# A change to a kernel

A Trainium2 kernel in raw Bass. Each change is traced through the code before it is run; then its result is given, and at the end why.

## The inputs

From the reference program:

~~~python
kernel_name = 'mk_dlrm_tower_d1_rec_r8_4579c4'
~~~

The reference program's inputs, by name, type and shape:

~~~text
dense_ctx: float32 [512, 16]
ids: int32 [512, 32]
tbl_0: float32 [12500, 256]
tbl_1: float32 [1250, 256]
tbl_2: float32 [1000, 256]
tbl_3: float32 [12500, 256]
tbl_4: float32 [1250, 256]
tbl_5: float32 [1000, 256]
tbl_6: float32 [12500, 256]
tbl_7: float32 [1250, 256]
tbl_8: float32 [1250, 256]
tbl_9: float32 [1000, 256]
tbl_10: float32 [1250, 256]
tbl_11: float32 [1250, 256]
tbl_12: float32 [1250, 256]
tbl_13: float32 [1000, 256]
tbl_14: float32 [1000, 256]
tbl_15: float32 [1250, 256]
tbl_16: float32 [1250, 256]
tbl_17: float32 [12500, 256]
tbl_18: float32 [12500, 256]
tbl_19: float32 [12500, 256]
tbl_20: float32 [1000, 256]
tbl_21: float32 [1000, 256]
tbl_22: float32 [1000, 256]
tbl_23: float32 [1250, 256]
tbl_24: float32 [1000, 256]
tbl_25: float32 [1250, 256]
tbl_26: float32 [1000, 256]
tbl_27: float32 [1250, 256]
tbl_28: float32 [1250, 256]
tbl_29: float32 [1000, 256]
tbl_30: float32 [1250, 256]
tbl_31: float32 [1000, 256]
W_top1: float32 [512, 512]
b_top1: float32 [512]
W_top2: float32 [512, 256]
b_top2: float32 [256]
W_top3: float32 [256, 1]
~~~

## The kernel

This version passes the check below.

~~~python
import concourse.bass as bass
from concourse import mybir
from contextlib import ExitStack
FIELDS = 32
DIM = 256
BATCH = 512
CONTEXT = 16
HIDDEN1 = 512
HIDDEN2 = 256
P = 128
LANES = P // FIELDS
HALVES = DIM // P
BLOCK = P
GROUPS = BLOCK // LANES
BLOCKS = BATCH // BLOCK
PAIR = 2
PAIRS = GROUPS // PAIR
QUAD = 4
QUADS = GROUPS // QUAD
PER_QUAD = QUAD // PAIR
OCTET = 8
OCTETS = GROUPS // OCTET
PER_OCTET = OCTET // PAIR
COLS = FIELDS // (P // FIELDS)
N1 = HIDDEN1 // P
N2 = HIDDEN2 // P
SPLIT_BUFS = 4
REFILL = GROUPS // 2
PART = LANES * OCTET
PARTS = P // PART
FOLDED_BEFORE = {PER_OCTET * (q + 2): q for q in range(OCTETS - 2)}
NARROW = HIDDEN1 // 2
W1_LOADS = 4
def dlrm_tower(nc, ids, tables, context_t, w1, w1c, b1, w2, b2, w3, out):
    fp32 = mybir.dt.float32
    int32 = mybir.dt.int32
    ALU = mybir.AluOpType
    ACT = mybir.ActivationFunctionType
    ctx = ExitStack()
    with ctx:
        def sb(name, shape, dt=fp32):
            return ctx.enter_context(nc.sbuf_tensor(name, shape, dt))
        def ps(name, shape):
            return ctx.enter_context(nc.psum_tensor(name, shape, fp32))
        def sem(name):
            return ctx.enter_context(nc.semaphore(name))
        ids_sb = sb("ids_sb", [P, 1 + BLOCKS * GROUPS], int32)
        rows_now = [sb(f"rows_now{half}", [P, REFILL], int32) for half in range(2)]
        ident = sb("ident", [P, P])
        emb = sb("emb", [P, GROUPS, DIM])
        split = sb("split", [P, SPLIT_BUFS, PAIR, HALVES, 2, P], mybir.dt.float32r)
        halved = sb("halved", [P, 2, QUAD, FIELDS])
        z = sb("z", [P, COLS, BLOCK])
        w1_sb = sb("w1_sb", [P, COLS, HIDDEN1])
        w1c_sb = sb("w1c_sb", [CONTEXT, HIDDEN1])
        w2_sb = sb("w2_sb", [P, N1, HIDDEN2])
        w3_sb = sb("w3_sb", [P, N2])
        b1_sb = sb("b1_sb", [P, N1])
        b2_sb = sb("b2_sb", [P, N2])
        context_sb = sb("context_sb", [CONTEXT, BATCH])
        fold = sb("fold", [P, PART])
        parts = [sb(f"parts{i}", [P, NARROW]) for i in range(2)]
        h1 = sb("h1", [P, N1, BLOCK])
        h2 = sb("h2", [P, N2, BLOCK])
        y = sb("y", [1, BATCH])
        turned_ps = [ps("turned_ps0", [P, PAIR, HALVES, P]), ps("turned_ps1", [P, PAIR, HALVES, P])]
        dots_ps = [ps(f"dots_ps{i}", [P, QUAD, 2, P]) for i in range(2)]
        tail_ps = [ps(f"tail_ps{i}", [P, 512]) for i in range(2)]
        h1_ps = [dots_ps[0][:, 0, 0, :], dots_ps[0][:, QUAD // 2, 0, :],
                 tail_ps[0][:, 0:BLOCK], tail_ps[1][:, 0:BLOCK]]
        h2_ps = [dots_ps[1][:, 0, 0, :], dots_ps[1][:, QUAD // 2, 0, :]]
        y_ps = tail_ps[0][0:1, BLOCK:2 * BLOCK]
        parts_ps = [tail_ps[i][:, 0:NARROW] for i in range(2)]
        folded_ps = [dots_ps[0][:, (n // 2) * (QUAD // 2) + n % 2, 0, 0:PART] for n in range(N1)]
        ids_in = sem("ids_in")
        refilled = [sem("refilled0"), sem("refilled1")]
        ident_zero = sem("ident_zero")
        ident_set = sem("ident_set")
        gathered = [sem(f"gathered{s}") for s in range(GROUPS)]
        w1_in = sem("w1_in")
        w1c_in = sem("w1c_in")
        w2_in = sem("w2_in")
        w3_in = sem("w3_in")
        b1_in = sem("b1_in")
        b2_in = sem("b2_in")
        context_in = sem("context_in")
        transposed = sem("transposed")
        rounded = sem("rounded")
        rest_set = sem("rest_set")
        dotted = sem("dotted")
        halved_set = sem("halved_set")
        z_set = sem("z_set")
        h1_done = sem("h1_done")
        h1_dve = sem("h1_dve")
        h1_act = sem("h1_act")
        h2_done = sem("h2_done")
        h2_dve = sem("h2_dve")
        h2_act = sem("h2_act")
        y_done = sem("y_done")
        fold_set = sem("fold_set")
        parts_done = sem("parts_done")
        parts_dve = sem("parts_dve")
        parts_act = sem("parts_act")
        folded = sem("folded")
        folded_dve = sem("folded_dve")
        folded_act = sem("folded_act")
        y_copied = sem("y_copied")
        stored = sem("stored")
        block = ctx.enter_context(nc.Block())
        @block.sync
        def _(sp):
            sp.dma_start(ids_sb[:, :], ids).then_inc(ids_in, 16)
            sp.dma_start(b1_sb[:, :], b1).then_inc(b1_in, 16)
            sp.dma_start(b2_sb[:, :], b2).then_inc(b2_in, 16)
            sp.dma_start(w3_sb[:, :], w3).then_inc(w3_in, 16)
            sp.dma_start(context_sb[:, :], context_t).then_inc(context_in, 16)
            sp.dma_start(w1c_sb[:, :], w1c).then_inc(w1c_in, 16)
            for i in range(W1_LOADS):
                sp.wait_ge(gathered[PAIR * (i + 1)], 16)
                planes = slice(i * COLS // W1_LOADS, (i + 1) * COLS // W1_LOADS)
                sp.dma_start(w1_sb[:, planes, :], w1[:, planes, :]).then_inc(w1_in, 16)
            sp.wait_ge(gathered[PAIR * (W1_LOADS + 1)], 16)
            sp.dma_start(w2_sb[:, :, :], w2.rearrange("(k p) m -> p k m", p=P)).then_inc(w2_in, 16)
            sp.wait_ge(y_copied, BLOCKS)
            sp.dma_start(out, y[:, :]).then_inc(stored, 16)
            sp.wait_ge(stored, 16)
        @block.gpsimd
        def _(pool):
            def gather(s):
                pool.indirect_dma_start(
                    emb[:, s, :], None, tables,
                    bass.IndirectOffsetOnAxis(ap=rows_now[s // REFILL][:, s % REFILL:s % REFILL + 1], axis=0),
                ).then_inc(gathered[s], 16)
            pool.memset(ident[:, :], 0.0).then_inc(ident_zero, 1)
            pool.wait_ge(ident_zero, 1)
            pool.affine_select(out=ident[:, :], in_=ident[:, :], compare_op=ALU.not_equal, fill=1.0,
                               base=0, pattern=[[-1, P]], channel_multiplier=1).then_inc(ident_set, 1)
            for s in range(GROUPS):
                if s % REFILL == 0:
                    pool.wait_ge(refilled[s // REFILL], 1)
                gather(s)
            with pool.Fori(1, BLOCKS) as t:
                for s in range(GROUPS):
                    if s % REFILL == 0:
                        pool.wait_ge(refilled[s // REFILL], t + 1)
                    if s % PAIR == 0:
                        pool.wait_ge(transposed, PAIRS * t + (s // PAIR + 1 - PAIRS))
                    if s % PAIR == 0:
                        pool.nop(nofuse=True)
                    gather(s)
        @block.tensor
        def _(pe):
            def transposes(k, t):
                for g in range(PAIR):
                    pe.wait_ge(gathered[PAIR * k + g], 16 * t + 16)
                    if g == 0 and k >= 2:
                        pe.wait_ge(rest_set, PAIRS * t + (k - 1))
                    for h in range(HALVES):
                        last = nc.tensor.transpose(turned_ps[k % 2][:, g, h, :],
                                                   emb[:, PAIR * k + g, h * P:(h + 1) * P], ident[:, :])
                last.then_inc(transposed, 1)
            def dots(k, t):
                q, first = divmod(PAIR * k, QUAD)
                pe.wait_ge(rest_set, PAIRS * t + (k + 1))
                if first == 0 and q >= 2:
                    pe.wait_ge(z_set, QUADS * t + (q - 1))
                for g in range(PAIR):
                    for h in range(HALVES):
                        parts_of_x = split[:, k % SPLIT_BUFS, g, h, :, :]
                        last = nc.tensor.matmul(dots_ps[q % 2][:, first + g, :, :], parts_of_x[:, 0, :],
                                                parts_of_x, start=(h == 0), stop=(h == HALVES - 1))
                last.then_inc(dotted, 1)
            def first_layer(t):
                pe.wait_ge(w1_in, 16 * W1_LOADS)
                pe.wait_ge(w1c_in, 16)
                pe.wait_ge(context_in, 16)
                pe.wait_ge(z_set, QUADS * t + (QUADS - 1))
                for n in range(N1):
                    nc.tensor.matmul(h1_ps[n], w1c_sb[:, n * P:(n + 1) * P],
                                     context_sb[:, bass.ds(t * BLOCK, BLOCK)], start=True, stop=False)
                pe.wait_ge(z_set, QUADS * t + QUADS)
                for n in range(N1):
                    for j in range(COLS):
                        last = nc.tensor.matmul(h1_ps[n], w1_sb[:, j, n * P:(n + 1) * P], z[:, j, :],
                                                start=False, stop=(j == COLS - 1))
                    last.then_inc(h1_done, 1)
                pe.wait_ge(h1_dve, t + 1)
                pe.wait_ge(h1_act, t + 1)
            def octet_parts(q, t):
                pe.wait_ge(z_set, QUADS * t + (QUADS // OCTETS) * (q + 1))
                if q:
                    pe.wait_ge(parts_dve, q)
                    pe.wait_ge(parts_act, q)
                for i in range(2):
                    for jj in range(COLS // PARTS):
                        for c in range(PARTS):
                            j = c * (COLS // PARTS) + jj
                            last = nc.tensor.matmul(parts_ps[i][c * PART:(c + 1) * PART, :],
                                                    z[:, j, q * PART:(q + 1) * PART],
                                                    w1_sb[:, j, i * NARROW:(i + 1) * NARROW],
                                                    start=(jj == 0), stop=(jj == COLS // PARTS - 1))
                    last.then_inc(parts_done, 1)
            def octet_fold(q, t):
                pe.wait_ge(fold_set, 1)
                pe.wait_ge(z_set, QUADS * t + min(QUADS // OCTETS * (q + 1) + 1, QUADS))
                at = t * BLOCK + q * PART
                for n in range(N1):
                    i, first = divmod(n * P, NARROW)
                    nc.tensor.matmul(folded_ps[n], w1c_sb[:, n * P:(n + 1) * P], context_sb[:, at:at + PART],
                                     start=True, stop=False)
                    if first == 0:
                        pe.wait_ge((parts_dve, parts_act)[i], q + 1)
                    last = nc.tensor.matmul(folded_ps[n], parts[i][:, first:first + P], fold[:, :],
                                            start=False, stop=True)
                    if first + P == NARROW:
                        last.then_inc(folded, 1)
            def next_layers(t):
                pe.wait_ge(w2_in, 16)
                for m in range(N2):
                    for n in range(N1):
                        last = nc.tensor.matmul(h2_ps[m], w2_sb[:, n, m * P:(m + 1) * P], h1[:, n, :],
                                                start=(n == 0), stop=(n == N1 - 1))
                    last.then_inc(h2_done, 1)
                pe.wait_ge(w3_in, 16)
                for m in range(N2):
                    pe.wait_ge((h2_dve, h2_act)[m], t + 1)
                    last = nc.tensor.matmul(y_ps, w3_sb[:, m:m + 1], h2[:, m, :],
                                            start=(m == 0), stop=(m == N2 - 1))
                last.then_inc(y_done, 1)
            pe.wait_ge(ident_set, 1)
            with pe.Fori(0, BLOCKS - 1) as t:
                for k in range(PAIRS):
                    transposes(k, t)
                    if k:
                        dots(k - 1, t)
                dots(PAIRS - 1, t)
                first_layer(t)
                next_layers(t)
            t = BLOCKS - 1
            for k in range(PAIRS):
                transposes(k, t)
                if k:
                    if k - 1 in FOLDED_BEFORE:
                        pe.wait_ge(folded_dve, FOLDED_BEFORE[k - 1] + 1)
                        pe.wait_ge(folded_act, FOLDED_BEFORE[k - 1] + 1)
                    dots(k - 1, t)
                q, step = divmod(k - PER_OCTET, PER_OCTET)
                if q >= 0 and step == 1:
                    octet_parts(q, t)
                if q >= 0 and step == 3:
                    octet_fold(q, t)
            dots(PAIRS - 1, t)
            octet_parts(OCTETS - 1, t)
            octet_fold(OCTETS - 1, t)
            pe.wait_ge(folded_dve, OCTETS)
            pe.wait_ge(folded_act, OCTETS)
            next_layers(t)
        def samples(t):
            return slice(t * BLOCK, (t + 1) * BLOCK) if isinstance(t, int) else bass.ds(t * BLOCK, BLOCK)
        def octet_step(k, copy_parts, relu_folded):
            q, step = divmod(k - PER_OCTET, PER_OCTET)
            if q >= 0 and step == 2:
                copy_parts(q)
            if q >= 1 and step == 0:
                relu_folded(q - 1)
        @block.vector
        def _(dve):
            def refill(half, at):
                nc.vector.tensor_scalar(rows_now[half][:, :], ids_sb[:, at], ids_sb[:, 0:1], None,
                                        ALU.add).then_inc(refilled[half], 1)
            def spread(q):
                octet, place = divmod(q * QUAD, OCTET)
                for lane in range(LANES):
                    first = octet * PART + lane * OCTET + place
                    for c in range(P // FIELDS):
                        at = lane * FIELDS + c * COLS
                        rows_of = slice(lane * FIELDS, (lane + 1) * FIELDS)
                        dst = z[c * FIELDS:(c + 1) * FIELDS, :, first:first + QUAD]
                        last = nc.vector.tensor_tensor(dst.rearrange("p j g -> p g j"),
                                                       dots_ps[q % 2][rows_of, :, 1, at:at + COLS],
                                                       halved[rows_of, q % 2, :, c * COLS:(c + 1) * COLS], ALU.add)
                last.then_inc(z_set, 1)
            def relu(dst, src, bias):
                return nc.vector.tensor_scalar(dst, src, bias, 0.0, ALU.add, ALU.max)
            def copy_parts(q):
                dve.wait_ge(parts_done, 2 * q + 1)
                nc.vector.tensor_copy(parts[0][:, :], parts_ps[0]).then_inc(parts_dve, 1)
            def relu_folded(q):
                dve.wait_ge(folded, 2 * q + 1)
                for n in range(N1 // 2):
                    last = relu(h1[:, n, q * PART:(q + 1) * PART], folded_ps[n], b1_sb[:, n:n + 1])
                last.then_inc(folded_dve, 1)
            def block_of(t, last):
                for k in range(PAIRS + 1):
                    if k == PAIRS // 2 + 1 and not last:
                        refill(0, bass.ds(t * GROUPS + (1 + GROUPS), REFILL))
                    if k == PAIRS and not last:
                        refill(1, bass.ds(t * GROUPS + (1 + GROUPS + REFILL), REFILL))
                    if last:
                        octet_step(k, copy_parts, relu_folded)
                    if k < PAIRS:
                        dve.wait_ge(rounded, PAIRS * t + (k + 1))
                        parts_of_x = split[:, k % SPLIT_BUFS, :, :, :, :]
                        nc.vector.tensor_tensor(parts_of_x[:, :, :, 1, :], turned_ps[k % 2][:, :, :, :],
                                                parts_of_x[:, :, :, 0, :].bitcast(fp32),
                                                ALU.subtract).then_inc(rest_set, 1)
                    if k % PER_QUAD == 0 and k:
                        dve.wait_ge(halved_set, QUADS * t + k // PER_QUAD)
                        spread(k // PER_QUAD - 1)
                if last:
                    copy_parts(OCTETS - 1)
                    relu_folded(OCTETS - 1)
                else:
                    for n in range(N1 // 2):
                        dve.wait_ge(h1_done, N1 * t + (n + 1))
                        done = relu(h1[:, n, :], h1_ps[n], b1_sb[:, n:n + 1])
                    done.then_inc(h1_dve, 1)
                dve.wait_ge(h2_done, N2 * t + 1)
                relu(h2[:, 0, :], h2_ps[0], b2_sb[:, 0:1]).then_inc(h2_dve, 1)
                dve.wait_ge(y_done, t + 1)
                nc.vector.tensor_copy(y[:, samples(t)], y_ps).then_inc(y_copied, 1)
            dve.wait_ge(ids_in, 16)
            refill(0, slice(1, 1 + REFILL))
            refill(1, slice(1 + REFILL, 1 + GROUPS))
            dve.wait_ge(ident_set, 1)
            nc.vector.tensor_reduce(fold[:, :], ident[:, :].rearrange("p (c s) -> p s c", c=PARTS),
                                    mybir.AxisListType.X, ALU.add).then_inc(fold_set, 1)
            dve.wait_ge(b1_in, 16)
            dve.wait_ge(b2_in, 16)
            with dve.Fori(0, BLOCKS - 1) as t:
                block_of(t, False)
            block_of(BLOCKS - 1, True)
        @block.scalar
        def _(act):
            def relu(dst, src, bias):
                return nc.scalar.activation(dst, src, ACT.Relu, bias=bias)
            def copy_parts(q):
                act.wait_ge(parts_done, 2 * q + 2)
                nc.scalar.copy(parts[1][:, :], parts_ps[1]).then_inc(parts_act, 1)
            def relu_folded(q):
                act.wait_ge(folded, 2 * q + 2)
                for n in range(N1 // 2, N1):
                    last = relu(h1[:, n, q * PART:(q + 1) * PART], folded_ps[n], b1_sb[:, n:n + 1])
                last.then_inc(folded_act, 1)
            def halve(q, t):
                act.wait_ge(dotted, PAIRS * t + PER_QUAD * (q + 1))
                if q >= 2:
                    act.wait_ge(z_set, QUADS * t + (q - 1))
                for lane in range(LANES):
                    of_lane = slice(lane * FIELDS, (lane + 1) * FIELDS)
                    last = nc.scalar.activation(halved[of_lane, q % 2, :, :], dots_ps[q % 2][of_lane, :, 0, of_lane],
                                                ACT.Copy, scale=0.5)
                last.then_inc(halved_set, 1)
            def block_of(t, last):
                for k in range(PAIRS + 1):
                    if last:
                        octet_step(k, copy_parts, relu_folded)
                    if k < PAIRS:
                        act.wait_ge(transposed, PAIRS * t + (k + 1))
                        if k >= SPLIT_BUFS:
                            act.wait_ge(dotted, PAIRS * t + (k - SPLIT_BUFS + 1))
                        nc.scalar.copy(split[:, k % SPLIT_BUFS, :, :, 0, :], turned_ps[k % 2][:, :, :, :])\
                            .then_inc(rounded, 1)
                    if k % PER_QUAD == 0 and k:
                        halve(k // PER_QUAD - 1, t)
                if last:
                    copy_parts(OCTETS - 1)
                    relu_folded(OCTETS - 1)
                else:
                    for n in range(N1 // 2, N1):
                        act.wait_ge(h1_done, N1 * t + (n + 1))
                        done = relu(h1[:, n, :], h1_ps[n], b1_sb[:, n:n + 1])
                    done.then_inc(h1_act, 1)
                act.wait_ge(h2_done, N2 * t + 2)
                relu(h2[:, 1, :], h2_ps[1], b2_sb[:, 1:2]).then_inc(h2_act, 1)
            act.wait_ge(b1_in, 16)
            act.wait_ge(b2_in, 16)
            with act.Fori(0, BLOCKS - 1) as t:
                block_of(t, False)
            block_of(BLOCKS - 1, True)
def _pair_rows():
    import numpy as np
    at = -np.ones((P, COLS), np.int64)
    i, j = np.triu_indices(FIELDS, k=1)
    at[(j // COLS) * FIELDS + i, j % COLS] = np.arange(len(i))
    at[(i // COLS) * FIELDS + j, i % COLS] = np.arange(len(i))
    return at
def kernel(**inputs):
    import numpy as np
    import concourse.bacc as bacc
    from concourse.bass_utils import run_bass_kernel_spmd
    tables = [np.asarray(inputs[f"tbl_{f}"]) for f in range(FIELDS)]
    first_row = np.concatenate([[0], np.cumsum([t.shape[0] for t in tables])[:-1]]).astype(np.int32)
    ids = np.asarray(inputs["ids"]).reshape(BLOCKS, OCTETS, LANES, OCTET, FIELDS)
    w1 = np.asarray(inputs["W_top1"])
    at = _pair_rows()
    w1_planes = np.zeros((P, COLS, HIDDEN1), w1.dtype)
    w1_planes[at >= 0] = w1[at[at >= 0]]
    arrays = {
        "ids": np.concatenate([np.tile(first_row, LANES).reshape(P, 1),
                               ids.transpose(2, 4, 0, 1, 3).reshape(P, BLOCKS * GROUPS)], axis=1),
        "tables": np.concatenate(tables, axis=0),
        "context_t": np.ascontiguousarray(np.asarray(inputs["dense_ctx"]).T),
        "w1": w1_planes,
        "w1c": np.ascontiguousarray(w1[-CONTEXT:]),
        "b1": np.ascontiguousarray(np.asarray(inputs["b_top1"]).reshape(N1, P).T),
        "w2": np.asarray(inputs["W_top2"]),
        "b2": np.ascontiguousarray(np.asarray(inputs["b_top2"]).reshape(N2, P).T),
        "w3": np.ascontiguousarray(np.asarray(inputs["W_top3"]).reshape(N2, P).T),
    }
    nc = bacc.Bacc("TRN2", target_bir_lowering=False, num_devices=1)
    args = [nc.dram_tensor(name, a.shape, mybir.dt.from_np(a.dtype), kind="ExternalInput").ap()
            for name, a in arrays.items()]
    out = nc.dram_tensor("y_out", (1, BATCH), mybir.dt.float32, kind="ExternalOutput").ap()
    dlrm_tower(nc, *args, out)
    r = run_bass_kernel_spmd(nc, [arrays], core_ids=[0])
    return r.results[0]["y_out"].reshape(BATCH, 1)
~~~

## The check

Each version is built for the chip and then run in the instruction-level simulator with its race detector on. The run must end, and the outputs must be finite and agree with the reference within bounds. A version can fail by a data race, a semaphore race, a deadlock, NaN or inf, wrong values, a read of memory that it has not written, or a refusal by the build. The simulator fills memory that was never written with NaN and refuses most reads of bytes that still belong to an earlier tile. The race detector takes semaphore waits and drains, with what follows from them, as order. Queue order serves between TensorE's matmuls and transposes, except in the row-tile case below; on another engine it does not order a compute instruction's write after an earlier compute instruction's read, whatever the distance. It also counts as data races, when nothing orders them, two engines on one PSUM bank and 32-partition quadrant, reads included; two matmuls from different row tiles of one tiling mode into one bank and quadrant; and two Pool instructions in which different Q7 cores both read or both write the same 16 partitions, the cores being counted from each operand's start partition. A wait on an engine's compute instruction covers its earlier compute instructions. Most reads of SBUF or PSUM bytes last written under another tensor's name are refused, padding included.

## Change 1, to the kernel above

~~~diff
--- before.py
+++ after.py
@@ -28,7 +28,6 @@
 REFILL = GROUPS // 2
 PART = LANES * OCTET
 PARTS = P // PART
-FOLDED_BEFORE = {PER_OCTET * (q + 2): q for q in range(OCTETS - 2)}
 NARROW = HIDDEN1 // 2
 W1_LOADS = 4
 def dlrm_tower(nc, ids, tables, context_t, w1, w1c, b1, w2, b2, w3, out):
@@ -51,6 +50,7 @@
         split = sb("split", [P, SPLIT_BUFS, PAIR, HALVES, 2, P], mybir.dt.float32r)
         halved = sb("halved", [P, 2, QUAD, FIELDS])
         z = sb("z", [P, COLS, BLOCK])
+        z_before = sb("z_before", [P, COLS, BLOCK])
         w1_sb = sb("w1_sb", [P, COLS, HIDDEN1])
         w1c_sb = sb("w1c_sb", [CONTEXT, HIDDEN1])
         w2_sb = sb("w2_sb", [P, N1, HIDDEN2])
@@ -66,9 +66,8 @@
         turned_ps = [ps("turned_ps0", [P, PAIR, HALVES, P]), ps("turned_ps1", [P, PAIR, HALVES, P])]
         dots_ps = [ps(f"dots_ps{i}", [P, QUAD, 2, P]) for i in range(2)]
         tail_ps = [ps(f"tail_ps{i}", [P, 512]) for i in range(2)]
-        h1_ps = [dots_ps[0][:, 0, 0, :], dots_ps[0][:, QUAD // 2, 0, :],
-                 tail_ps[0][:, 0:BLOCK], tail_ps[1][:, 0:BLOCK]]
-        h2_ps = [dots_ps[1][:, 0, 0, :], dots_ps[1][:, QUAD // 2, 0, :]]
+        h1_ps = [tail_ps[n % 2][:, 0:BLOCK] for n in range(N1)]
+        h2_ps = [tail_ps[m][:, 0:BLOCK] for m in range(N2)]
         y_ps = tail_ps[0][0:1, BLOCK:2 * BLOCK]
         parts_ps = [tail_ps[i][:, 0:NARROW] for i in range(2)]
         folded_ps = [dots_ps[0][:, (n // 2) * (QUAD // 2) + n % 2, 0, 0:PART] for n in range(N1)]
@@ -90,6 +89,7 @@
         dotted = sem("dotted")
         halved_set = sem("halved_set")
         z_set = sem("z_set")
+        z_moved = sem("z_moved")
         h1_done = sem("h1_done")
         h1_dve = sem("h1_dve")
         h1_act = sem("h1_act")
@@ -148,6 +148,11 @@
                     if s % PAIR == 0:
                         pool.nop(nofuse=True)
                     gather(s)
+        def relu_step(k, last):
+            n, rest = (k - 3, 0) if last else divmod(k - 4, 2)
+            return n if 0 <= n < N1 and rest == 0 else None
+        def samples(t):
+            return slice(t * BLOCK, (t + 1) * BLOCK) if isinstance(t, int) else bass.ds(t * BLOCK, BLOCK)
         @block.tensor
         def _(pe):
             def transposes(k, t):
@@ -156,9 +161,9 @@
                     if g == 0 and k >= 2:
                         pe.wait_ge(rest_set, PAIRS * t + (k - 1))
                     for h in range(HALVES):
-                        last = nc.tensor.transpose(turned_ps[k % 2][:, g, h, :],
+                        done = nc.tensor.transpose(turned_ps[k % 2][:, g, h, :],
                                                    emb[:, PAIR * k + g, h * P:(h + 1) * P], ident[:, :])
-                last.then_inc(transposed, 1)
+                done.then_inc(transposed, 1)
             def dots(k, t):
                 q, first = divmod(PAIR * k, QUAD)
                 pe.wait_ge(rest_set, PAIRS * t + (k + 1))
@@ -167,42 +172,69 @@
                 for g in range(PAIR):
                     for h in range(HALVES):
                         parts_of_x = split[:, k % SPLIT_BUFS, g, h, :, :]
-                        last = nc.tensor.matmul(dots_ps[q % 2][:, first + g, :, :], parts_of_x[:, 0, :],
+                        done = nc.tensor.matmul(dots_ps[q % 2][:, first + g, :, :], parts_of_x[:, 0, :],
                                                 parts_of_x, start=(h == 0), stop=(h == HALVES - 1))
-                last.then_inc(dotted, 1)
-            def first_layer(t):
-                pe.wait_ge(w1_in, 16 * W1_LOADS)
-                pe.wait_ge(w1c_in, 16)
-                pe.wait_ge(context_in, 16)
-                pe.wait_ge(z_set, QUADS * t + (QUADS - 1))
+                done.then_inc(dotted, 1)
+            def first_layer(n, terms, before):
+                if n == 0 and 0 in terms:
+                    pe.wait_ge(z_moved, before + 1)
+                    pe.wait_ge(w1c_in, 16)
+                    pe.wait_ge(w1_in, 16 * W1_LOADS)
+                    pe.wait_ge(context_in, 16)
+                if n >= 2 and 0 in terms:
+                    pe.wait_ge((h1_dve, h1_act)[n % 2], N1 // 2 * before + n // 2)
+                for term in terms:
+                    if term < COLS:
+                        nc.tensor.matmul(h1_ps[n], w1_sb[:, term, n * P:(n + 1) * P], z_before[:, term, :],
+                                         start=(term == 0), stop=False)
+                    else:
+                        nc.tensor.matmul(h1_ps[n], w1c_sb[:, n * P:(n + 1) * P], context_sb[:, samples(before)],
+                                         start=False, stop=True).then_inc(h1_done, 1)
+            def second_layer(m):
+                pe.wait_ge(w2_in, 16)
                 for n in range(N1):
-                    nc.tensor.matmul(h1_ps[n], w1c_sb[:, n * P:(n + 1) * P],
-                                     context_sb[:, bass.ds(t * BLOCK, BLOCK)], start=True, stop=False)
-                pe.wait_ge(z_set, QUADS * t + QUADS)
-                for n in range(N1):
-                    for j in range(COLS):
-                        last = nc.tensor.matmul(h1_ps[n], w1_sb[:, j, n * P:(n + 1) * P], z[:, j, :],
-                                                start=False, stop=(j == COLS - 1))
-                    last.then_inc(h1_done, 1)
-                pe.wait_ge(h1_dve, t + 1)
-                pe.wait_ge(h1_act, t + 1)
+                    done = nc.tensor.matmul(h2_ps[m], w2_sb[:, n, m * P:(m + 1) * P], h1[:, n, :],
+                                            start=(n == 0), stop=(n == N1 - 1))
+                done.then_inc(h2_done, 1)
+            def output(of):
+                pe.wait_ge(w3_in, 16)
+                for m in range(N2):
+                    pe.wait_ge((h2_dve, h2_act)[m], of + 1)
+                    done = nc.tensor.matmul(y_ps, w3_sb[:, m:m + 1], h2[:, m, :],
+                                            start=(m == 0), stop=(m == N2 - 1))
+                done.then_inc(y_done, 1)
+            def layers_step(k, t):
+                if 2 <= k < 2 + 2 * N1:
+                    n, half = divmod(k - 2, 2)
+                    first_layer(n, range(half * COLS // 2, COLS // 2 + half * (COLS // 2 + 1)), t - 1)
+                if k == 11:
+                    pe.wait_ge(h1_dve, N1 // 2 * t)
+                    pe.wait_ge(h1_act, N1 // 2 * t)
+                if k in (11, 12):
+                    second_layer(k - 11)
+                if k == 14:
+                    output(t - 1)
             def octet_parts(q, t):
                 pe.wait_ge(z_set, QUADS * t + (QUADS // OCTETS) * (q + 1))
                 if q:
                     pe.wait_ge(parts_dve, q)
                     pe.wait_ge(parts_act, q)
+                else:
+                    pe.wait_ge(y_copied, t)
                 for i in range(2):
                     for jj in range(COLS // PARTS):
                         for c in range(PARTS):
                             j = c * (COLS // PARTS) + jj
-                            last = nc.tensor.matmul(parts_ps[i][c * PART:(c + 1) * PART, :],
+                            done = nc.tensor.matmul(parts_ps[i][c * PART:(c + 1) * PART, :],
                                                     z[:, j, q * PART:(q + 1) * PART],
                                                     w1_sb[:, j, i * NARROW:(i + 1) * NARROW],
                                                     start=(jj == 0), stop=(jj == COLS // PARTS - 1))
-                    last.then_inc(parts_done, 1)
+                    done.then_inc(parts_done, 1)
             def octet_fold(q, t):
                 pe.wait_ge(fold_set, 1)
-                pe.wait_ge(z_set, QUADS * t + min(QUADS // OCTETS * (q + 1) + 1, QUADS))
+                if q:
+                    pe.wait_ge(folded_dve, q)
+                    pe.wait_ge(folded_act, q)
                 at = t * BLOCK + q * PART
                 for n in range(N1):
                     i, first = divmod(n * P, NARROW)
@@ -210,76 +242,82 @@
                                      start=True, stop=False)
                     if first == 0:
                         pe.wait_ge((parts_dve, parts_act)[i], q + 1)
-                    last = nc.tensor.matmul(folded_ps[n], parts[i][:, first:first + P], fold[:, :],
+                    done = nc.tensor.matmul(folded_ps[n], parts[i][:, first:first + P], fold[:, :],
                                             start=False, stop=True)
                     if first + P == NARROW:
-                        last.then_inc(folded, 1)
-            def next_layers(t):
-                pe.wait_ge(w2_in, 16)
-                for m in range(N2):
-                    for n in range(N1):
-                        last = nc.tensor.matmul(h2_ps[m], w2_sb[:, n, m * P:(m + 1) * P], h1[:, n, :],
-                                                start=(n == 0), stop=(n == N1 - 1))
-                    last.then_inc(h2_done, 1)
-                pe.wait_ge(w3_in, 16)
-                for m in range(N2):
-                    pe.wait_ge((h2_dve, h2_act)[m], t + 1)
-                    last = nc.tensor.matmul(y_ps, w3_sb[:, m:m + 1], h2[:, m, :],
-                                            start=(m == 0), stop=(m == N2 - 1))
-                last.then_inc(y_done, 1)
+                        done.then_inc(folded, 1)
+            def last_step(k, t):
+                if 2 <= k < 2 + N1:
+                    first_layer(k - 2, range(COLS + 1), t - 1)
+                if k == 7:
+                    pe.wait_ge(h1_dve, N1 // 2 * t)
+                    pe.wait_ge(h1_act, N1 // 2 * t)
+                if k in (7, 8):
+                    second_layer(k - 7)
+                if k == 9:
+                    output(t - 1)
+                if k == 11:
+                    octet_parts(0, t)
+                if k == 12:
+                    pe.wait_ge(z_set, QUADS * t + 5)
+                    octet_fold(0, t)
+                if k == 13:
+                    octet_parts(1, t)
+                if k == 15:
+                    octet_parts(2, t)
+                    pe.wait_ge(z_set, QUADS * t + 7)
+                    octet_fold(1, t)
             pe.wait_ge(ident_set, 1)
-            with pe.Fori(0, BLOCKS - 1) as t:
+            for k in range(PAIRS):
+                transposes(k, 0)
+                if k:
+                    dots(k - 1, 0)
+            dots(PAIRS - 1, 0)
+            with pe.Fori(1, BLOCKS - 1) as t:
                 for k in range(PAIRS):
                     transposes(k, t)
                     if k:
                         dots(k - 1, t)
+                    layers_step(k, t)
                 dots(PAIRS - 1, t)
-                first_layer(t)
-                next_layers(t)
             t = BLOCKS - 1
             for k in range(PAIRS):
                 transposes(k, t)
+                if k == 13:
+                    pe.wait_ge(folded_dve, 1)
+                    pe.wait_ge(folded_act, 1)
                 if k:
-                    if k - 1 in FOLDED_BEFORE:
-                        pe.wait_ge(folded_dve, FOLDED_BEFORE[k - 1] + 1)
-                        pe.wait_ge(folded_act, FOLDED_BEFORE[k - 1] + 1)
                     dots(k - 1, t)
-                q, step = divmod(k - PER_OCTET, PER_OCTET)
-                if q >= 0 and step == 1:
-                    octet_parts(q, t)
-                if q >= 0 and step == 3:
-                    octet_fold(q, t)
+                last_step(k, t)
             dots(PAIRS - 1, t)
-            octet_parts(OCTETS - 1, t)
-            octet_fold(OCTETS - 1, t)
+            octet_fold(2, t)
+            octet_parts(3, t)
+            octet_fold(3, t)
             pe.wait_ge(folded_dve, OCTETS)
             pe.wait_ge(folded_act, OCTETS)
-            next_layers(t)
-        def samples(t):
-            return slice(t * BLOCK, (t + 1) * BLOCK) if isinstance(t, int) else bass.ds(t * BLOCK, BLOCK)
-        def octet_step(k, copy_parts, relu_folded):
-            q, step = divmod(k - PER_OCTET, PER_OCTET)
-            if q >= 0 and step == 2:
-                copy_parts(q)
-            if q >= 1 and step == 0:
-                relu_folded(q - 1)
+            for m in range(N2):
+                second_layer(m)
+            output(t)
         @block.vector
         def _(dve):
+            def columns(at):
+                return slice(at, at + REFILL) if isinstance(at, int) else bass.ds(at, REFILL)
             def refill(half, at):
                 nc.vector.tensor_scalar(rows_now[half][:, :], ids_sb[:, at], ids_sb[:, 0:1], None,
                                         ALU.add).then_inc(refilled[half], 1)
-            def spread(q):
+            def spread(q, t):
+                dve.wait_ge(halved_set, QUADS * t + (q + 1))
                 octet, place = divmod(q * QUAD, OCTET)
                 for lane in range(LANES):
                     first = octet * PART + lane * OCTET + place
                     for c in range(P // FIELDS):
                         at = lane * FIELDS + c * COLS
-                        rows_of = slice(lane * FIELDS, (lane + 1) * FIELDS)
+                        of_lane = slice(lane * FIELDS, (lane + 1) * FIELDS)
                         dst = z[c * FIELDS:(c + 1) * FIELDS, :, first:first + QUAD]
-                        last = nc.vector.tensor_tensor(dst.rearrange("p j g -> p g j"),
-                                                       dots_ps[q % 2][rows_of, :, 1, at:at + COLS],
-                                                       halved[rows_of, q % 2, :, c * COLS:(c + 1) * COLS], ALU.add)
-                last.then_inc(z_set, 1)
+                        done = nc.vector.tensor_tensor(dst.rearrange("p j g -> p g j"),
+                                                       dots_ps[q % 2][of_lane, :, 1, at:at + COLS],
+                                                       halved[of_lane, q % 2, :, c * COLS:(c + 1) * COLS], ALU.add)
+                done.then_inc(z_set, 1)
             def relu(dst, src, bias):
                 return nc.vector.tensor_scalar(dst, src, bias, 0.0, ALU.add, ALU.max)
             def copy_parts(q):
@@ -288,48 +326,64 @@
             def relu_folded(q):
                 dve.wait_ge(folded, 2 * q + 1)
                 for n in range(N1 // 2):
-                    last = relu(h1[:, n, q * PART:(q + 1) * PART], folded_ps[n], b1_sb[:, n:n + 1])
-                last.then_inc(folded_dve, 1)
-            def block_of(t, last):
+                    done = relu(h1[:, n, q * PART:(q + 1) * PART], folded_ps[n], b1_sb[:, n:n + 1])
+                done.then_inc(folded_dve, 1)
+            def relu_second(t):
+                dve.wait_ge(h2_done, N2 * t + 1)
+                relu(h2[:, 0, :], h2_ps[0], b2_sb[:, 0:1]).then_inc(h2_dve, 1)
+            def copy_y(t):
+                dve.wait_ge(y_done, t + 1)
+                nc.vector.tensor_copy(y[:, samples(t)], y_ps).then_inc(y_copied, 1)
+            def layers_step(k, t, last):
+                n = relu_step(k, last)
+                if n is not None and n % 2 == 0:
+                    dve.wait_ge(h1_done, N1 * (t - 1) + (n + 1))
+                    relu(h1[:, n, :], h1_ps[n], b1_sb[:, n:n + 1]).then_inc(h1_dve, 1)
+                if k == (8 if last else 12):
+                    relu_second(t - 1)
+                if k == (10 if last else 15):
+                    copy_y(t - 1)
+            def block_of(t, first=False, last=False):
                 for k in range(PAIRS + 1):
                     if k == PAIRS // 2 + 1 and not last:
-                        refill(0, bass.ds(t * GROUPS + (1 + GROUPS), REFILL))
+                        refill(0, columns(t * GROUPS + (1 + GROUPS)))
                     if k == PAIRS and not last:
-                        refill(1, bass.ds(t * GROUPS + (1 + GROUPS + REFILL), REFILL))
-                    if last:
-                        octet_step(k, copy_parts, relu_folded)
+                        refill(1, columns(t * GROUPS + (1 + GROUPS + REFILL)))
+                    if not first:
+                        layers_step(k, t, last)
+                    if last and k in (12, 14, 16):
+                        copy_parts((k - 12) // 2)
+                    if last and k == 13:
+                        relu_folded(0)
+                    if last and k == 16:
+                        relu_folded(1)
                     if k < PAIRS:
                         dve.wait_ge(rounded, PAIRS * t + (k + 1))
                         parts_of_x = split[:, k % SPLIT_BUFS, :, :, :, :]
                         nc.vector.tensor_tensor(parts_of_x[:, :, :, 1, :], turned_ps[k % 2][:, :, :, :],
                                                 parts_of_x[:, :, :, 0, :].bitcast(fp32),
                                                 ALU.subtract).then_inc(rest_set, 1)
+                    if k == PER_QUAD and not first:
+                        dve.wait_ge(z_moved, t)
                     if k % PER_QUAD == 0 and k:
-                        dve.wait_ge(halved_set, QUADS * t + k // PER_QUAD)
-                        spread(k // PER_QUAD - 1)
-                if last:
-                    copy_parts(OCTETS - 1)
-                    relu_folded(OCTETS - 1)
-                else:
-                    for n in range(N1 // 2):
-                        dve.wait_ge(h1_done, N1 * t + (n + 1))
-                        done = relu(h1[:, n, :], h1_ps[n], b1_sb[:, n:n + 1])
-                    done.then_inc(h1_dve, 1)
-                dve.wait_ge(h2_done, N2 * t + 1)
-                relu(h2[:, 0, :], h2_ps[0], b2_sb[:, 0:1]).then_inc(h2_dve, 1)
-                dve.wait_ge(y_done, t + 1)
-                nc.vector.tensor_copy(y[:, samples(t)], y_ps).then_inc(y_copied, 1)
+                        spread(k // PER_QUAD - 1, t)
             dve.wait_ge(ids_in, 16)
-            refill(0, slice(1, 1 + REFILL))
-            refill(1, slice(1 + REFILL, 1 + GROUPS))
+            refill(0, columns(1))
+            refill(1, columns(1 + REFILL))
             dve.wait_ge(ident_set, 1)
             nc.vector.tensor_reduce(fold[:, :], ident[:, :].rearrange("p (c s) -> p s c", c=PARTS),
                                     mybir.AxisListType.X, ALU.add).then_inc(fold_set, 1)
             dve.wait_ge(b1_in, 16)
             dve.wait_ge(b2_in, 16)
-            with dve.Fori(0, BLOCKS - 1) as t:
-                block_of(t, False)
-            block_of(BLOCKS - 1, True)
+            block_of(0, first=True)
+            with dve.Fori(1, BLOCKS - 1) as t:
+                block_of(t)
+            block_of(BLOCKS - 1, last=True)
+            relu_folded(2)
+            copy_parts(3)
+            relu_folded(3)
+            relu_second(BLOCKS - 1)
+            copy_y(BLOCKS - 1)
         @block.scalar
         def _(act):
             def relu(dst, src, bias):
@@ -340,21 +394,40 @@
             def relu_folded(q):
                 act.wait_ge(folded, 2 * q + 2)
                 for n in range(N1 // 2, N1):
-                    last = relu(h1[:, n, q * PART:(q + 1) * PART], folded_ps[n], b1_sb[:, n:n + 1])
-                last.then_inc(folded_act, 1)
+                    done = relu(h1[:, n, q * PART:(q + 1) * PART], folded_ps[n], b1_sb[:, n:n + 1])
+                done.then_inc(folded_act, 1)
+            def relu_second(t):
+                act.wait_ge(h2_done, N2 * t + 2)
+                relu(h2[:, 1, :], h2_ps[1], b2_sb[:, 1:2]).then_inc(h2_act, 1)
+            def layers_step(k, t, last):
+                if k == 1:
+                    act.wait_ge(z_set, QUADS * t)
+                    nc.scalar.copy(z_before[:, :, :], z[:, :, :]).then_inc(z_moved, 1)
+                n = relu_step(k, last)
+                if n is not None and n % 2 == 1:
+                    act.wait_ge(h1_done, N1 * (t - 1) + (n + 1))
+                    relu(h1[:, n, :], h1_ps[n], b1_sb[:, n:n + 1]).then_inc(h1_act, 1)
+                if k == (9 if last else 13):
+                    relu_second(t - 1)
             def halve(q, t):
                 act.wait_ge(dotted, PAIRS * t + PER_QUAD * (q + 1))
                 if q >= 2:
                     act.wait_ge(z_set, QUADS * t + (q - 1))
                 for lane in range(LANES):
                     of_lane = slice(lane * FIELDS, (lane + 1) * FIELDS)
-                    last = nc.scalar.activation(halved[of_lane, q % 2, :, :], dots_ps[q % 2][of_lane, :, 0, of_lane],
+                    done = nc.scalar.activation(halved[of_lane, q % 2, :, :], dots_ps[q % 2][of_lane, :, 0, of_lane],
                                                 ACT.Copy, scale=0.5)
-                last.then_inc(halved_set, 1)
-            def block_of(t, last):
+                done.then_inc(halved_set, 1)
+            def block_of(t, first=False, last=False):
                 for k in range(PAIRS + 1):
-                    if last:
-                        octet_step(k, copy_parts, relu_folded)
+                    if not first:
+                        layers_step(k, t, last)
+                    if last and k in (12, 14, 16):
+                        copy_parts((k - 12) // 2)
+                    if last and k == 13:
+                        relu_folded(0)
+                    if last and k == 16:
+                        relu_folded(1)
                     if k < PAIRS:
                         act.wait_ge(transposed, PAIRS * t + (k + 1))
                         if k >= SPLIT_BUFS:
@@ -363,21 +436,16 @@
                             .then_inc(rounded, 1)
                     if k % PER_QUAD == 0 and k:
                         halve(k // PER_QUAD - 1, t)
-                if last:
-                    copy_parts(OCTETS - 1)
-                    relu_folded(OCTETS - 1)
-                else:
-                    for n in range(N1 // 2, N1):
-                        act.wait_ge(h1_done, N1 * t + (n + 1))
-                        done = relu(h1[:, n, :], h1_ps[n], b1_sb[:, n:n + 1])
-                    done.then_inc(h1_act, 1)
-                act.wait_ge(h2_done, N2 * t + 2)
-                relu(h2[:, 1, :], h2_ps[1], b2_sb[:, 1:2]).then_inc(h2_act, 1)
             act.wait_ge(b1_in, 16)
             act.wait_ge(b2_in, 16)
-            with act.Fori(0, BLOCKS - 1) as t:
-                block_of(t, False)
-            block_of(BLOCKS - 1, True)
+            block_of(0, first=True)
+            with act.Fori(1, BLOCKS - 1) as t:
+                block_of(t)
+            block_of(BLOCKS - 1, last=True)
+            relu_folded(2)
+            copy_parts(3)
+            relu_folded(3)
+            relu_second(BLOCKS - 1)
 def _pair_rows():
     import numpy as np
     at = -np.ones((P, COLS), np.int64)
~~~

### Trace

1. The diff, in order:
   - `FOLDED_BEFORE` is removed.
   - `z_before` [128, 8, 128] is added in SBUF, 4096 bytes per partition.
   - `h1_ps[0]`, `h1_ps[1]` and `h2_ps` move from `dots_ps` to columns 0:128 of `tail_ps[0]` and `tail_ps[1]`.
   - Semaphore `z_moved` is added; `relu_step` is new and `samples` moves up.
   - PE: the first layer is cut by n and term and reads `z_before`. The layers of block t-1 run inside block t. Block 0 is peeled. `octet_parts` gains a `y_copied` wait, and `octet_fold` trades its z_set wait for folded waits. The last block gets a hand schedule, `last_step`.
   - DVE: `columns`, `spread(q, t)`, `relu_second`, `copy_y`, `layers_step`, a z_moved wait at k=2, and `copy_parts`/`relu_folded` at fixed k.
   - ACT: the z copy at k=1, and the same fixed k for `copy_parts`/`relu_folded`.

2. Space and operands. PSUM stays at 2 banks turned, 4 dots and 2 tail, which is 8. SBUF growth is 4 KiB on a total of about 100 KiB. The z copy is a ScalarE SBUF-to-SBUF fp32 copy, which is legal. `z_before` is fully written before PE reads it, because `spread` covers all four c groups, all 8 planes and all 128 samples of z.

3. Could dots(0, t) overwrite `dots_ps[0]` while block t-1 is still read, now that first_layer's `z_set` wait is gone? dots(0, t) waits `rest_set` >= 16t+1. That increment comes from DVE after spread(7) of block t-1, and spread(7) waited `halved_set` 8t, which is ACT's halve(7). A wait on an engine's compute instruction covers its earlier compute instructions, so both readers are ordered. `turned_ps` is covered by dots(15) waiting rest_set 16t+16 at the end of each block. `split` at k=0..3 is covered by `transposed` 16t+1, which follows dots(15, t-1) on PE. `halved` for q=0,1 is covered by the dotted chain. Closed.

4. z and z_before. ACT at k=1 waits `z_set` 8t: 8 for t=1, 16 for t=2, 24 for t=3. It then copies and raises z_moved to t. DVE waits `z_moved` >= t at k=2 before spread(0), so z is not overwritten early. PE waits `z_moved` >= before+1 = t. The old z_before was last read by PE at k=9 of block t-1, and ACT's halve(7) there waited dotted 16t, which is later on PE. Closed.

5. Loop layers, t=1. PE runs n=0 at k=2,3 (terms 0..3, then 4..8), n=1 at 4,5, n=2 at 6,7 and n=3 at 8,9. At k=6 PE waits h1_dve >= 1, raised by DVE's relu at k=4 after h1_done 1. At k=8 it waits h1_act >= 1, raised by ACT at k=6. DVE's n=2 relu at k=8 and ACT's n=3 relu at k=10 give 2 and 2, matching the waits for 2t at k=11. h2_done becomes 1 at k=11 and 2 at k=12; DVE reads at 12 and ACT at 13. PE's output at k=14 waits both to 1, and DVE copies y at k=15. For t=2 the same values shift by 4, 2, 2, 2 and 1. No wait needs a later step of the same trip, so no cycle appears.

6. Tail banks between blocks. Does PE's h1 n=0 write at k=2 meet copy_y of the previous block in `tail_ps[0]`? z_moved implies z_set 8t, which follows copy_y at k=15 on DVE. `tail_ps[1]` was last read by ACT at k=13, before its z copy. The layers have one group open per bank at a time, so no `start=True` of theirs clears a live group. Closed.

7. Refill. Block 0 uses slices 33:49 and 49:65; block 2 uses 97:113 and 113:129 of 129 columns. At k=9 DVE has waited rounded 16t+9, which implies the gathers up to s=17 have landed. Closed.

8. Last block, t=3, first part. PE runs n=0..3 at k=2..5, with relus at k=3..6. At k=7 the waits are h1_dve >= 6 and h1_act >= 6, which is two per block over three blocks. Second layers run at 7 and 8 and output at 9. copy_y at k=10 brings y_copied to 3. octet_parts(0) at k=11 waits `y_copied` 3, so `tail_ps[0]` is free; h2_act >= 3 freed `tail_ps[1]`.

9. Folds against dots. octet_fold(0) at k=12 waits z_set 29, so q=4 is out of `dots_ps[0]`. Before dots(12), at k=13, PE waits folded_dve and folded_act >= 1, so q=6 overwrites nothing unread. octet_fold(1) at k=15 waits z_set 31, so q=6 has been read. n=0,1 lie in one bank, read by DVE, and n=2,3 in the next, read by ACT. Closed.

10. Are the `parts` buffers safe under the new order? `parts = [... for i in range(2)]` holds the two hidden halves of one octet; nothing in it is indexed by q. DVE always writes `parts[0][:, :]` and ACT always writes `parts[1][:, :]`.
    - Octet 0: parts at k=11, copies at k=12, fold at k=12.
    - Octet 1: octet_parts(1) at k=13 follows fold(0) on PE, so parts_done >= 3 orders the copies at k=14 after fold(0)'s reads.
    - At k=15 PE runs `octet_parts(2, t)` first, then the z_set wait and `octet_fold(1, t)`. octet_parts(2) raises parts_done to 5 and then 6. Only after that does fold(1) read `parts[i][:, first:first + P]`, needing octet 1's data.

11. Does anything else hold copy_parts(2) behind fold(1)? DVE at k=16 runs copy_parts((16-12)//2 = 2) with only `dve.wait_ge(parts_done, 2 * q + 1)`, that is 5. DVE's earlier wait, at k=15, is rounded 64, from ACT after transposed 64. transposes(15) is issued at the start of PE's k=15, before fold(1). `folded` >= 3, which would follow fold(1), is waited in relu_folded(1), after copy_parts(2). spread(7) with its halved_set wait is later too.
    ACT at k=16 is alike: parts_done >= 6, then the write of `parts[1]`, with dotted 64 waited only afterwards in halve(7).
    In fold(1), `parts_dve >= 2` has no upper bound, so it also passes once the third copy has been made. The z_set 31 wait lets fold(1) start after spread(6) but does not hold DVE back. Nothing therefore orders the DVE write of `parts[0]` (or the ACT write of `parts[1]`) with PE's reads in fold(1). The passing kernel issued fold(q) before octet_parts(q+1), so its parts_done wait gave this order.

12. Rest of the tail. After the loop PE runs fold(2), parts(3), fold(3), so parts_done 7 and 8 follow fold(2). relu_folded(2), copy_parts(3), relu_folded(3) match that order. fold(2) waits folded_dve 2 and folded_act 2, and dots(15) only touches `dots_ps[1]`. Final waits reach 4, and y_copied reaches 4 for the store. No deadlock is seen: copy_parts(2) and relu_folded(1) both need only PE work that can proceed.

13. Weighing. The only fault found is the overwrite of `parts[0]` and `parts[1]` by copy_parts(2) against fold(1)'s unordered reads in the last block. The missing edge exists on every schedule, so the detector should report it whether or not the values come out right. Wrong values are possible but would come second. The forecast is a data race in SBUF.

Verdict before the run: it fails with a data race (chance of passing: 4 in 100).

### Result

The version failed with a data race.

~~~text
RaceCondition: Single-core race (core 0)
READ(parts0) without proper synchronization with prior op WRITE(parts0) which is DVE instruction #586, but this READ is only synchronized with DVE instructions through #584.
Prior Instruction I-1888 : DVE TensorCopy wait:S[parts_done]>=5 out=[dt.float32@parts0_set:[[256, 128], [1, 256]]] in=[dt.float32@tail_ps0_set:[[512, 128], [1, 256]]]  update:S[parts_dve]++1
Current Instruction I-1196 :  PE Matmult wait:S[parts_dve]>=2 out=[dt.float32@dots_ps0_set:[[1024, 128], [1, 32]]] in=[dt.float32@fold_set:[[32, 128], [1, 32]], dt.float32@parts0_set:[[256, 128], [1, 128]]] start_tensor_calc=False stop_tensor_calc=True tile_size=(128, 128) tile_position=(0, 0) 
~~~

## Trying a fix

Steps 10 and 11 found this fault. DVE instruction #586, waiting `parts_done` >= 5, is copy_parts(2); the PE matmul is fold(1), waiting `parts_dve` >= 2 and synchronized with DVE only through #584. Issuing octet_parts(2) after fold(1) restores the order for `parts[0]` and `parts[1]`.

~~~diff
--- before.py
+++ after.py
@@ -265,7 +265,7 @@
                     octet_parts(1, t)
                 if k == 15:
-                    octet_parts(2, t)
                     pe.wait_ge(z_set, QUADS * t + 7)
                     octet_fold(1, t)
+                    octet_parts(2, t)
             pe.wait_ge(ident_set, 1)
             for k in range(PAIRS):
~~~

Both third copies wait for `parts_done` 5 and 6, which now follow fold(1)'s reads on PE. Fold(1) needs `z_set` 31, the second parts copies and folded counts of 1, all available without octet_parts(2), so no cycle appears. Counts and space stay unchanged. Fold(2) already precedes octet_parts(3). The remaining risk is a second fault hidden in the final tail, whose waits look complete. Chance of passing: 90 in 100.

The patched version passed the check.

The pass confirms that the missing order was the failure's cause and that no second fault hid behind it for the checker; the patched version was not run on a chip. The patch cures the fault for `parts[0]` and `parts[1]` alike. It gives up an overlap: `octet_parts(2, t)` can no longer run before `z_set` 31. By the code, calling `relu_folded(1)` before `copy_parts(2)` at k == 16 on DVE and ACT would also give the order; that version was not run.

## Why change 1 failed

The deciding rule is the checker's, stated in the message: the read must be ordered with the write. Before the change, the kernel issued fold(q) before parts(q+1), so the wait on `parts_done` ordered each overwrite after the reads. The Trainium skill's architecture overview says engines run in parallel and synchronize only through semaphores, so a chip could fold octet 2's partial sums into octet 1 (not run).

The trace in hindsight. Steps 10 and 11 decided it. Step 13's rank of the race ahead of wrong values holds.

Step 2 is false in "a total of about 100 KiB": the buffers sum to 91428 bytes per partition, about 89.3 KiB, `z_before` included. Nothing rested on it.

The patched version keeps the new `z_before`, the tail banks and all of the schedule but the place of `octet_parts(2, t)` at k == 15, so the doubts closed in steps 3 to 9 and 12 are settled for the checker. The ACT side of the race, `parts[1]`, is not named by the message; the same missing order stood in the code. No step rested on left-out lines.

To carry over. When a software pipeline is reordered so that stage one of the next item is issued before the last stage of the current one, check each single buffer between them: a wait for "at least" the current count does not stop the next overwrite. Look for a wait by the writer, direct or through other engines, on an increment that comes after the last read.
